# A change to a kernel

A Trainium2 kernel in raw Bass. Each change is traced through the code before it is run; then its result is given, and at the end why.

## The inputs

From the reference program:

~~~python
kernel_name = 'mk_sandwich_d1_jaxref_r4_f955a5'
~~~

The reference program's inputs, by name, type and shape:

~~~text
L0_attn_x: float32 [4, 1024, 256]
L0_attn_Wq: float32 [256, 512]
L0_attn_bq: float32 [512]
L0_attn_Wk: float32 [256, 512]
L0_attn_bk: float32 [512]
L0_attn_Wv: float32 [256, 512]
L0_attn_bv: float32 [512]
L0_attn_Wo: float32 [512, 256]
L0_attn_bo: float32 [256]
L0_attn_alpha: float32 [8, 64]
L0_attn_aug_param: float32 [1, 8, 64]
L0_attn_ln_scale: float32 [256]
L0_attn_ln_bias: float32 [256]
L0_ffn_slot_query: float32 [1, 16, 256]
L0_ffn_d_Wq: float32 [256, 256]
L0_ffn_d_Wk: float32 [256, 256]
L0_ffn_d_Wv: float32 [256, 256]
L0_ffn_d_Wo: float32 [256, 256]
L0_ffn_d_bq: float32 [256]
L0_ffn_d_bk: float32 [256]
L0_ffn_d_bv: float32 [256]
L0_ffn_d_bo: float32 [256]
L0_ffn_c_Wq: float32 [256, 256]
L0_ffn_c_Wk: float32 [256, 256]
L0_ffn_c_Wv: float32 [256, 256]
L0_ffn_c_Wo: float32 [256, 256]
L0_ffn_c_bq: float32 [256]
L0_ffn_c_bk: float32 [256]
L0_ffn_c_bv: float32 [256]
L0_ffn_c_bo: float32 [256]
L0_ffn_e_ln_g: float32 [16, 256]
L0_ffn_e_ln_b: float32 [16, 256]
L0_ffn_e_W1: float32 [16, 256, 1024]
L0_ffn_e_b1: float32 [16, 1024]
L0_ffn_e_Wg: float32 [16, 256, 1024]
L0_ffn_e_bg: float32 [16, 1024]
L0_ffn_e_W2: float32 [16, 1024, 256]
L0_ffn_e_b2: float32 [16, 256]
~~~

## The kernel

This version passes the check below. Parts that the changes do not touch are left out, as marked.

~~~python
import concourse.bass as bass
from concourse import mybir
from contextlib import ExitStack
F32 = mybir.dt.float32
F32R = mybir.dt.float32r
ALU = mybir.AluOpType
ACT = mybir.ActivationFunctionType
X = mybir.AxisListType.X
P = 128
B, S, D = 4, 1024, 256
KC = D // P
INNER, HEADS = 512, 8
CH = INNER // P
T = 512
TJ = T // P
HALVES = S // T
# ... lines 17 to 24 left out
RING = 3
# ... lines 26 to 50 left out
class Unit:
    def __init__(self, b, h):
        self.b, self.h, self.n = b, h, b * HALVES + h
    def next(self):
        return Unit(self.b, 1) if self.h == 0 else Unit(self.b + 1, 0)
    def prev(self):
        return Unit(self.b, 0) if self.h == 1 else Unit(self.b - 1, 1)
def build(nc, a, out):
    ctx = ExitStack()
    with ctx:
# ... lines 61 to 64 left out
        x1_dram = nc.dram_tensor("x1_scratch", (B, HALVES, P, TJ, D), F32).ap()
# ... lines 66 to 102 left out
        x, x_res = x_pair[:, 0], x_pair[:, 1]
# ... lines 104 to 114 left out
        xn2 = sb("xn2", [P, HALVES * TJ, D])
# ... lines 116 to 127 left out
        mv3 = sb("mv3", [P, TJ, 2])
        mv4 = sb("mv4", [P, TJ, 2])
        r1 = sb("r1", [P, 2, TJ])
        r2 = sb("r2", [P, 2, TJ])
        r3 = sb("r3", [P, 2, TJ])
        r4 = sb("r4", [P, 2, TJ])
# ... lines 134 to 142 left out
        ring = sb("ring", [P, RING, GROUP, 1024])
# ... lines 144 to 187 left out
        qh_in = late.rearrange("p (h m s) -> p h m s", h=2 * HALVES, m=HM)[:, 0:HALVES]
        x1_in = late2.rearrange("p (h j d) -> p h j d", h=2 * HALVES, d=D)[:, 0:HALVES]
# ... lines 190 to 200 left out
        x_in, xr_in = sem("x_in"), sem("xr_in")
# ... lines 202 to 204 left out
        piece_in = [sem(f"piece_in{i}") for i in range(RING)]
        qh_back = [sem("qh_back0"), sem("qh_back1")]
        x1_back = [sem("x1_back0"), sem("x1_back1")]
        consts_made, sel_split, tanh_alpha, rates_made = sem("consts_made"), sem("sel_split"), sem("tanh_alpha"), sem("rates_made")
        w_hi_made, w_lo_made, rows_hi, rows_lo, rows_zero, rows_twice = (
            sem("w_hi_made"), sem("w_lo_made"), sem("rows_hi"), sem("rows_lo"), sem("rows_zero"), sem("rows_twice"))
        fold_pe, fold_dve, m_hi_made, m_lo_made = sem("fold_pe"), sem("fold_dve"), sem("m_hi_made"), sem("m_lo_made")
        ln1_stats, ln1_rate, xn_made = sem("ln1_stats"), sem("ln1_rate"), sem("xn_made")
        t1_done, x_hi_made, x_lo_made = sem("t1_done"), sem("x_hi_made"), sem("x_lo_made")
# ... lines 214 to 219 left out
        gain_made, ln3_stats, ln3_rate, ln3_made = sem("gain_made"), sem("ln3_stats"), sem("ln3_rate"), sem("ln3_made")
        x1_made, ln4_stats, ln4_rate, xn2_made = sem("x1_made"), sem("ln4_stats"), sem("ln4_rate"), sem("xn2_made")
        t2_done, x2_hi_made, x2_lo_made = sem("t2_done"), sem("x2_hi_made"), sem("x2_lo_made")
        s_done, qp_done, s_made, qh_made = sem("s_done"), sem("qp_done"), sem("s_made"), sem("qh_made")
        smax_made, p_made, pn_made = sem("smax_made"), sem("p_made"), sem("pn_made")
        pt_done, pt_made, z_pair, zt_made = sem("pt_done"), sem("pt_made"), sem("z_pair"), sem("zt_made")
# ... lines 226 to 236 left out
        x_dram = a["L0_attn_x"].rearrange("b (h j p) d -> b h p j d", h=HALVES, j=TJ)
# ... lines 238 to 247 left out
        def _(sp):
            for _, name, n in VECTORS:
# ... lines 250 to 252 left out
                elif len(vector.shape) == 3:
                    vector = vector.rearrange("o h d -> (o h d)")
                first = at_row[name][0]
                sp.dma_start(vec_rows[first:first + n, :], vector.rearrange("(c p) -> c p", p=P)).then_inc(vec_in, 16)
# ... lines 257 to 259 left out
            sp.dma_start(x, x_dram[0, 0]).then_inc(x_in, 16)
            sp.dma_start(dwq, chunks(a["L0_ffn_d_Wq"])).then_inc(fold_in, 16)
            sp.dma_start(dwk, chunks(a["L0_ffn_d_Wk"])).then_inc(fold_in, 16)
            sp.dma_start(cwq, chunks(a["L0_ffn_c_Wq"])).then_inc(fold_in, 16)
            sp.dma_start(slot_in, a["L0_ffn_slot_query"].rearrange("o s d -> (o s) d")).then_inc(fold_in, 16)
            sp.dma_start(wo[:], chunks(a["L0_attn_Wo"])).then_inc(fold_in, 16)
            for i, name in enumerate(("L0_attn_bo", "L0_ffn_c_bo")):
                sp.dma_start(bias_rows[:, i], row(a[name], 1)).then_inc(small_in, 16)
            sp.dma_start(lns_r[:], row(a["L0_attn_ln_scale"])).then_inc(small_in, 16)
            sp.dma_start(lnb_r[:], row(a["L0_attn_ln_bias"])).then_inc(small_in, 16)
            sp.wait_ge(xn_made, 1)
            sp.dma_start(x, x_dram[0, 1]).then_inc(x_in, 16)
            def piece(g, k):
                w = a[("L0_ffn_e_W1", "L0_ffn_e_Wg", "L0_ffn_e_W2")[k // 2]]
# ... lines 274 to 285 stand in the diff
                if u.n is not None and not (isinstance(u.n, int) and u.n == HALVES * B - 1):
                    w = u.next()
                    sp.dma_start(x_res, x_dram[w.b, w.h]).then_inc(xr_in, 16)
                sp.wait_ge(qh_made, HM * (u.n + 1))
                sp.dma_start(qh_dram[u.b, :, :, u.h * T:(u.h + 1) * T], qh[:]).then_inc(qh_out, 16)
            def stage(b, first, last):
                for h in range(HALVES):
                    u = Unit(b, h)
# ... lines 294 to 306 stand in the diff
                sp.dma_start(dst, chunks(a["L0_ffn_" + name])).then_inc(late_in, 16)
            sp.dma_start(dbv_r, row(a["L0_ffn_d_bv"], 64)).then_inc(late_in, 16)
            sp.dma_start(dbo_r, row(a["L0_ffn_d_bo"], 64)).then_inc(late_in, 16)
            for b in range(B):
                rows = slice(b * NS, (b + 1) * NS)
                sp.dma_start(slot_r[rows, :], a["L0_ffn_slot_query"].rearrange("o s d -> (o s) d")).then_inc(late_in, 16)
                sp.dma_start(eg_r[rows, :], a["L0_ffn_e_ln_g"]).then_inc(late_in, 16)
                sp.dma_start(eb_r[rows, :], a["L0_ffn_e_ln_b"]).then_inc(late_in, 16)
            sp.wait_ge(wo_done, 2 * HALVES * B)
            sp.dma_start(b1t[:, 0], a["L0_ffn_e_b1"].rearrange("e (p c) -> p e c", p=P)).then_inc(late_in, 16)
            sp.dma_start(b1t[:, 1], a["L0_ffn_e_bg"].rearrange("e (p c) -> p e c", p=P)).then_inc(late_in, 16)
            def refill(g, k):
                sp.wait_ge(piece_used, PIECES * g + k + 1)
                piece(g if k < RING else g + 1, (k + RING) % PIECES)
# ... lines 321 to 323 left out
            for k in range(RING):
                refill(NS // GROUP - 1, k)
            sp.wait_ge(qh_out, 16 * HALVES * B)
            sp.wait_ge(x1_out, 16 * HALVES * B)
# ... lines 328 to 344 left out
            for h in range(HALVES):
# ... lines 346 to 357 left out
        def _(pool):
# ... lines 359 to 375 left out
            link(nc.gpsimd.affine_select(out=sel_raw, in_=sel_raw, compare_op=ALU.not_equal, fill=1.0, base=0,
                                         pattern=[[-2, CH], [-1, 2], [0, 64]], channel_multiplier=1))
            nc.gpsimd.affine_select(out=sel_raw, in_=sel_raw, compare_op=ALU.not_equal, fill=1.0, base=-32,
                                    pattern=[[-2, CH], [-1, 2], [0, 64]], channel_multiplier=1).then_inc(consts_made, 1)
            def rate(mv, r, n, ready, at, done):
                pool.wait_ge(ready, at)
                link(nc.gpsimd.tensor_tensor(r[:, 0, 0:n], mv[:, :, 1], minus_half[:, 0:n], ALU.pow))
                nc.gpsimd.tensor_tensor(r[:, 1, 0:n], mv[:, :, 0], r[:, 0, 0:n], ALU.mult).then_inc(done, 1)
            def q_state(u, c):
                pool.wait_ge(scan_made, CH * u.n + c + 1)
                nc.gpsimd.tensor_tensor(v[:, u.h, c], q[:, u.h, c], st[:, c % 2], ALU.mult).then_inc(qst_made, 1)
            def stage(b, first, last):
                for h in range(HALVES):
                    u = Unit(b, h)
# ... lines 390 to 407 stand in the diff
            pool.wait_ge(small_in, 16 * SMALL_LOADS)
            stage(0, True, False)
            with pool.Fori(1, B - 1) as b:
                own.enter(b - 1, POOL_OWN)
                stage(b, False, False)
                own.leave(B - 2)
            stage(B - 1, False, True)
            u = Unit(B - 1, 1)
            rate(mv2, r2, TJ, ln2_stats, u.n + 1, ln2_rate)
            rate(mv3, r3, TJ, ln3_stats, u.n + 1, ln3_rate)
            rate(mv4, r4, TJ, ln4_stats, u.n + 1, ln4_rate)
            pool.wait_ge(wo_done, 2 * HALVES * B)
            nc.gpsimd.memset(hcur, 0.0)
            nc.gpsimd.memset(at, 0.0).then_inc(pads_made, 1)
# ... lines 422 to 438 left out
            def f_turn(b):
                for i in range(PAIRS):
# ... lines 441 to 443 left out
                    if rated.there:
                        if rated.after(2):
                            pool.wait_ge(f_norm2, rated.n - 1)
                        rate(mv5[:, rated.i % 2], r5[:, rated.i % 2], 2, f_stats, rated.n + 1, f_rate)
# ... lines 448 to 458 left out
        def _(act):
# ... lines 460 to 462 left out
            nc.scalar.copy(sel[:], sel_raw.rearrange("r c a n -> r c (a n)")).then_inc(sel_split, 1)
# ... lines 464 to 472 left out
            def ln1(u):
                act.wait_ge(ln1_rate, u.n + 1)
                if not (isinstance(u.n, int) and u.n == 0):
                    act.wait_ge(t1_done, KC * u.n)
                for j in range(TJ):
                    ins = nc.scalar.activation(xn[:, j], x[:, j], ACT.Identity,
                                               bias=r1[:, 1, j:j + 1], scale=r1[:, 0, j:j + 1])
                ins.then_inc(xn_made, 1)
            def ln3(u):
                act.wait_ge(ln3_rate, u.n + 1)
                for j in range(TJ):
                    ins = nc.scalar.activation(o[:, j], o[:, j], ACT.Identity,
                                               bias=r3[:, 1, j:j + 1], scale=r3[:, 0, j:j + 1])
                ins.then_inc(ln3_made, 1)
# ... lines 487 to 492 left out
            def qv(u, c):
                act.wait_ge(q_done, CH * u.n + c + 1)
                if not (isinstance(u.b, int) and u.b == 0):
                    act.wait_ge(qst_made, CH * (u.n - 2) + c + 1)
                    act.wait_ge(inner_made, CH * (u.n - 2) + c + 1)
                nc.scalar.activation(q[:, u.h, c], bank[0][:], ACT.Identity, bias=bq_c[:, c:c + 1]).then_inc(q_made, 1)
                act.wait_ge(v_done, CH * u.n + c + 1)
                if not (isinstance(u.b, int) and u.b == 0):
                    act.wait_ge(wo_done, 2 * (u.n - 1))
                nc.scalar.activation(v[:, u.h, c], bank[2][:], ACT.Identity, bias=bv2[:, c:c + 1],
                                     scale=keep2[:, c:c + 1]).then_inc(v_made, 1)
            def tanh_q(u, c):
                act.wait_ge(q_made, CH * u.n + c + 1)
                if not (isinstance(u.n, int) and u.n == 0 and c < 2):
                    act.wait_ge(inner_made, CH * u.n + c - 1)
                nc.scalar.activation(th[:, c % 2], q[:, u.h, c], ACT.Tanh, scale=aug_half[:, c:c + 1]).then_inc(th_made, 1)
            def softmax_exp(u):
                act.wait_ge(cen_made, u.n + 1)
                nc.scalar.activation(att[:], att[:], ACT.Exp, scale=RECUR_SCALE).then_inc(exp_made, 1)
            def att_high(u):
                act.wait_ge(att_t_done, u.n + 1)
# ... lines 514 to 525 stand in the diff
                        act.wait_ge(pt_done, 4 * u.b)
                    nc.scalar.activation(sc[:, m, u.h * T:(u.h + 1) * T], bank[m][:], ACT.Identity,
                                         bias=m_bias[:, m:m + 1]).then_inc(s_made, 1)
                for m in range(HM):
                    act.wait_ge(qp_done, HM * u.n + m + 1)
                    if m == 0 and not (isinstance(u.n, int) and u.n == 0):
                        act.wait_ge(qh_out, 16 * u.n)
                    nc.scalar.activation(qh[:, m], bank[(2, 0)[m]][:], ACT.Identity,
                                         bias=cbq_c[:, m:m + 1]).then_inc(qh_made, 1)
            def slot_exp(b):
                act.wait_ge(smax_made, b + 1)
# ... lines 537 to 549 stand in the diff
                        .then_inc(zt_made, 1)
# ... lines 551 to 557 stand in the diff
                ins.then_inc(xn2_made, 1)
            def stage(b, first, last):
                for h in range(HALVES):
                    u = Unit(b, h)
                    ahead = not (last and h == 1)
                    p = None if first and h == 0 else u.prev()
                    with_slots = h == 1 and not first
                    softmax_exp(u)
                    if ahead:
                        qv(u.next(), 0)
                    att_high(u)
# ... lines 569 to 594 stand in the diff
            ln1(Unit(0, 1))
            for c in range(CH):
                qv(Unit(0, 0), c)
            x_high(Unit(0, 1))
            act.wait_ge(fold_pe, 3)
            nc.scalar.copy(m_hi[:], bank[6][:].rearrange("p (k n) -> p k n", k=KC)).then_inc(m_hi_made, 1)
            stage(0, True, False)
            with act.Fori(1, B - 1) as b:
                stage(b, False, False)
            stage(B - 1, False, True)
# ... lines 605 to 613 stand in the diff
                for k in range(KC):
                    ins = nc.scalar.copy(hcur[:, k, :, 0:B],
                                         ht[:, k, :, bass.ds(g * GROUP, GROUP)].rearrange("p b j -> p j b"))
                ins.then_inc(hcur_made, 1)
                act.wait_ge(piece_used, PIECES * g + 2)
                nc.scalar.copy(u_sb[:, 0:512], bank[0][:])
                nc.scalar.copy(u_sb[:, 512:1024], bank[1][:]).then_inc(u_out, 1)
                act.wait_ge(ug_made, g + 1)
                nc.scalar.activation(eug.rearrange("p w c j b -> p (w c j b)"),
                                     ug.rearrange("p w c j b -> p (w c j b)"), ACT.Exp, scale=-1.0).then_inc(eug_made, 1)
                act.wait_ge(piece_used, PIECES * g + 6)
                nc.scalar.copy(ysb, bank[0][:, 0:D]).then_inc(y_out, 1)
            act.wait_ge(vp_done, 1)
            for i in range(4):
# ... lines 628 to 662 left out
        def _(dve):
# ... lines 664 to 681 left out
            def ln1(u):
                dve.wait_ge(x_in, 16 * (u.n + 1))
                if not (isinstance(u.n, int) and u.n == 0):
                    dve.wait_ge(ln1_rate, u.n)
                moments(lambda j: x[:, j], mv1, EPS, ln1_stats)
            def x_low(u):
                for k in range(KC):
                    dve.wait_ge(x_hi_made, KC * u.n + k + 1)
                    nc.vector.tensor_tensor(x_lo[:, k], bank[3 + k][:], x_hi[:, k], ALU.subtract).then_inc(x_lo_made, 1)
            def q_times_k(u, c):
                dve.wait_ge(q_made, CH * u.n + c + 1)
                dve.wait_ge(k_done, CH * u.n + c + 1)
                if not (isinstance(u.n, int) and u.n == 0 and c < 2):
                    dve.wait_ge(sum_done, CH * u.n + c - 1)
                nc.vector.scalar_tensor_tensor(out=qk[:, c % 2], in0=bank[1][:], scalar=bk_c[:, c:c + 1],
                                               in1=q[:, u.h, c], op0=ALU.add, op1=ALU.mult).then_inc(qk_made, 1)
# ... lines 698 to 712 left out
            def recur(u, c):
                dve.wait_ge(spread_done, CH * u.n + c + 1)
                dve.wait_ge(v_made, CH * u.n + c + 1)
                nc.vector.tensor_tensor(v[:, u.h, c], bank[6 + c % 2][:], v[:, u.h, c], ALU.mult).then_inc(val_made, 1)
                dve.wait_ge(val_made, CH * u.n + c + 1)
                if not (isinstance(u.n, int) and u.n == 0 and c < 2):
                    dve.wait_ge(qst_made, CH * u.n + c - 1)
                initial = 0.0 if u.h == 0 else carry[:, c:c + 1]
                nc.vector.tensor_tensor_scan(st[:, c % 2], decay[:, c:c + 1].to_broadcast([P, T]), v[:, u.h, c],
                                             initial, ALU.mult, ALU.add).then_inc(scan_made, 1)
                if u.h == 0:
                    dve.wait_ge(scan_made, CH * u.n + c + 1)
                    link(nc.vector.tensor_copy(carry[:, c:c + 1], st[:, c % 2, T - 1:T]))
# ... lines 726 to 747 left out
            def ln3(u):
                dve.wait_ge(gain_made, u.n + 1)
                moments(lambda j: o[:, j], mv3, EPS, ln3_stats)
            def ln4(u):
                dve.wait_ge(ln3_made, u.n + 1)
                dve.wait_ge(xr_in, 16 * (u.n + 1))
                if not (isinstance(u.n, int) and u.n == 0):
                    dve.wait_ge(x1_out, 16 * u.n)
                    dve.wait_ge(xn2_made, u.n)
                nc.vector.tensor_tensor(x1[:], o[:], x_res, ALU.add).then_inc(x1_made, 1)
                dve.wait_ge(x1_made, u.n + 1)
                moments(lambda j: x1[:, j], mv4, EPS, ln4_stats)
            def x2_low(u):
                for k in range(KC):
                    dve.wait_ge(x2_hi_made, KC * u.n + k + 1)
                    nc.vector.tensor_tensor(x2_lo[:, k], bank[3 + k][:], x2_hi[:, k], ALU.subtract).then_inc(x2_lo_made, 1)
            def slot_max(b):
                dve.wait_ge(s_made, HM * HALVES * (b + 1))
                link(nc.vector.tensor_reduce(cmx[:], sc[:], X, ALU.max))
                nc.vector.tensor_scalar(cneg[:], cmx[:], -SCORE_SCALE, None, ALU.mult).then_inc(smax_made, 1)
            def slot_norm(b):
                dve.wait_ge(p_made, HM * (b + 1))
                link(nc.vector.reciprocal(crec[:], csum[:]))
                for m in range(HM):
                    nc.vector.tensor_scalar(sc[:, m], sc[:, m], crec[:, m:m + 1], None, ALU.mult).then_inc(pn_made, 1)
            def stage(b, first, last):
                for h in range(HALVES):
                    u = Unit(b, h)
                    ahead = not (last and h == 1)
                    p = None if first and h == 0 else u.prev()
                    with_slots = h == 1 and not first
                    softmax(u)
                    if p:
                        ln2(p)
                    if ahead:
                        q_times_k(u.next(), 0)
                    if p:
# ... lines 785 to 820 stand in the diff
            link(ins)
            nc.vector.memset(ones_parts[0:1, :].bitcast(F32), 1.0)
            nc.vector.memset(ones_parts[32:33, :].bitcast(F32), 1.0).then_inc(rows_zero, 1)
            dve.wait_ge(vec_turned, 1)
            nc.vector.tensor_copy(vec[:], bank[7][:, 0:VROWS]).then_inc(vec_made, 1)
            dve.wait_ge(tanh_alpha, 1)
            nc.vector.tensor_scalar(decay[:], alpha_c, 0.5, 0.5, ALU.mult, ALU.add)
            link(nc.vector.tensor_scalar(keep2[:], alpha_c, -1.0, 1.0, ALU.mult, ALU.add))
            nc.vector.tensor_tensor(bv2[:], bv_c, keep2[:], ALU.mult)
            nc.vector.tensor_scalar(aug_half[:], aug_c, 0.5, None, ALU.mult).then_inc(rates_made, 1)
            ln1(Unit(0, 0))
            for k in range(KC):
                dve.wait_ge(w_hi_made, k + 1)
                nc.vector.tensor_tensor(w_lo[:, k], w_raw[:, k], w_hi[:, k], ALU.subtract).then_inc(w_lo_made, 1)
# ... lines 835 to 837 left out
            nc.vector.tensor_tensor(bo_parts[32:33, :], bias_rows[:, 0], bo_parts[0:1, :], ALU.subtract).then_inc(rows_lo, 1)
            nc.vector.tensor_tensor(cbo_parts[32:33, :], bias_rows[:, 1], cbo_parts[0:1, :], ALU.subtract).then_inc(rows_lo, 1)
            dve.wait_ge(w_hi_made, KC + 1)
            nc.vector.tensor_tensor(cq_lo[:], cwq, cq_hi[:], ALU.subtract).then_inc(w_lo_made, 1)
            x_low(Unit(0, 0))
            ln1(Unit(0, 1))
            for c in range(CH):
                q_times_k(Unit(0, 0), c)
            x_low(Unit(0, 1))
# ... lines 847 to 858 left out
            nc.vector.tensor_tensor(m_lo[:], bank[6][:].rearrange("p (k n) -> p k n", k=KC), m_hi[:], ALU.subtract) \
                .then_inc(m_lo_made, 1)
# ... lines 861 to 866 left out
            u = Unit(B - 1, 1)
# ... lines 868 to 871 left out
            ln3(u)
            ln4(u)
            x2_low(u)
            slot_max(B - 1)
            slot_norm(B - 1)
# ... lines 877 to 972 left out
        def _(pe):
            def t1(u, prev):
                pe.wait_ge(xn_made, u.n + 1)
                for k in range(KC):
                    prev(k)
# ... lines 978 to 980 left out
            def project(dst, w_h, w_l, x_h, x_l, cols, done):
                n = 0
                for k in range(KC):
                    for w, r in ((w_h, x_h), (w_h, x_l), (w_l, x_h)):
                        ins = nc.tensor.matmul(dst, w[:, k, cols], r[:, k], start=n == 0, stop=n == 3 * KC - 1)
                        n += 1
                ins.then_inc(done, 1)
            def qkv(u, c, free):
                if c == 0:
                    pe.wait_ge(x_hi_made, KC * (u.n + 1))
                    pe.wait_ge(x_lo_made, KC * (u.n + 1))
                cols = slice(c * P, (c + 1) * P)
                for w, done in ((0, q_done), (1, k_done), (2, v_done)):
# ... lines 994 to 997 left out
                    project(bank[w][:], w_hi[:, :, w], w_lo[:, :, w], x_hi, x_lo, cols, done)
# ... lines 999 to 1012 left out
            def spread(u, c):
                if c == 0:
                    pe.wait_ge(att_lo_made, u.n + 1)
                if c >= 2:
                    pe.wait_ge(val_made, CH * u.n + c - 1)
                elif not (isinstance(u.n, int) and u.n == 0):
                    pe.wait_ge(ln2_made, u.n)
                nc.tensor.matmul(bank[6 + c % 2][:], sel[:, c], att_parts[:], start=True, stop=True) \
                    .then_inc(spread_done, 1)
            def out_project(u):
                pe.wait_ge(inner_made, CH * (u.n + 1))
                for p in range(2):
                    for j in (2 * p, 2 * p + 1):
                        for c in range(CH):
                            ins = nc.tensor.matmul(bank[6 + p][:, (j % 2) * D:(j % 2 + 1) * D],
                                                   v[:, u.h, c, j * P:(j + 1) * P], wo[:, c], start=c == 0, stop=False)
# ... lines 1029 to 1043 stand in the diff
                    ins.then_inc(t2_done, 1)
                pe.wait_ge(x2_hi_made, KC * (u.n + 1))
                pe.wait_ge(x2_lo_made, KC * (u.n + 1))
                late = isinstance(u.n, int) and u.n + 2 >= HALVES * B
                for m in range(HM):
                    if m == 0 and late:
                        pe.wait_ge(qh_made, HM * u.n)
                    elif m == 0:
                        pe.wait_ge(q_made, CH * (u.n + 3))
                    elif after_slots:
                        pe.wait_ge(zt_made, KC * u.b)
                    elif final:
                        pe.wait_ge(s_made, HM * u.n)
                    else:
                        pe.wait_ge(qk_made, CH * (u.n + 3))
                    project(bank[m][:], m_hi, m_lo, x2_hi, x2_lo, slice(m * P, (m + 1) * P), s_done)
                for m in range(HM):
                    if m == 1:
                        pe.wait_ge(s_made, HM * u.n + 1)
                    elif after_slots:
                        pe.wait_ge(zt_made, KC * u.b)
                    elif final:
                        pe.wait_ge(qh_made, HM * u.n)
                    else:
                        pe.wait_ge(v_made, CH * (u.n + 3))
                    project(bank[(2, 0)[m]][:], cq_hi, cq_lo, x2_hi, x2_lo, slice(m * P, (m + 1) * P), qp_done)
# ... lines 1070 to 1076 stand in the diff
                    for i in range(2):
                        for m in range(HM):
                            ins = nc.tensor.transpose(bank[3 + t % 2][:, i * HQ + m * P:i * HQ + (m + 1) * P],
                                                      sc[:, m, (2 * t + i) * P:(2 * t + i + 1) * P], ident[:])
                    ins.then_inc(pt_done, 1)
                def add(t):
                    pe.wait_ge(pt_made, 4 * b + t + 1)
                    if t == 0:
                        if ahead:
                            pe.wait_ge(qk_made, CH * (HALVES * b + 5))
                            pe.wait_ge(v_made, CH * (HALVES * b + 5))
                        else:
                            pe.wait_ge(s_made, HM * HALVES * (b + 1))
                            pe.wait_ge(qh_made, HM * (HALVES * b + 1) + 1)
                    for i in range(2):
                        for k in range(KC):
                            ins = nc.tensor.matmul(bank[1 + k][:, 0:HQ], xn2[:, 2 * t + i, k * P:(k + 1) * P], pt[:, t % 2, i],
                                                   start=t + i == 0, stop=t == 3 and i == 1)
                    ins.then_inc(z_pair, 1)
                turn(0)
                for t in range(4):
                    if t < 3:
                        turn(t + 1)
                    add(t)
            def stage(b, first, last):
                for h in range(HALVES):
                    u = Unit(b, h)
                    ahead = not (last and h == 1)
                    w = u.next()
                    head_sums(u, 3)
                    def banks012(i):
                        if first:
                            pe.wait_ge((q_made, qk_made, v_made)[i], CH * w.n)
                        elif i == 0:
                            pe.wait_ge(qh_made, HM * (w.n - 2))
                        elif i == 1:
                            pe.wait_ge(s_made, HM * (w.n - 2))
# ... lines 1114 to 1125 stand in the diff
                    if ahead:
                        qkv(w, 1, banks012)
                        head_sums(w, 0)
                    spread(u, 0)
                    spread(u, 1)
                    if ahead:
                        qkv(w, 2, banks012)
                        head_sums(w, 1)
                    spread(u, 2)
                    spread(u, 3)
                    if ahead:
                        qkv(w, 3, banks012)
# ... lines 1138 to 1148 stand in the diff
            t1(Unit(0, 0), lambda k: None)
            pe.wait_ge(w_lo_made, KC)
            for c in range(CH):
                qkv(Unit(0, 0), c, lambda i: None)
                if c:
                    head_sums(Unit(0, 0), c - 1)
            t1(Unit(0, 1), lambda k: pe.wait_ge(x_lo_made, k + 1))
            pe.wait_ge(fold_in, 16 * FOLD_LOADS)
            pe.wait_ge(small_in, 16 * SMALL_LOADS)
            for k in range(KC):
                nc.tensor.transpose(bank[7][:, k * NS:(k + 1) * NS], slot_in[:, k * P:(k + 1) * P], ident[0:NS, 0:NS])
            for m in range(HM):
                for k in range(KC):
                    ins = nc.tensor.transpose(bank[6][:, m * D + k * P:m * D + (k + 1) * P], dwk[:, k, m * P:(m + 1) * P], ident[:])
# ... lines 1163 to 1168 left out
            ins.then_inc(fold_pe, 1)
            pe.wait_ge(fold_dve, 2)
            for k in range(KC):
                for m in range(HM):
                    nc.tensor.matmul(bank[6][:, k * HQ + m * P:k * HQ + (m + 1) * P], wkt[:, m, k * P:(k + 1) * P], qbd[:, m],
                                     start=True, stop=True)
            for m in range(HM):
                ins = nc.tensor.matmul(bank[7][:, m:m + 1], qbd[:, m], dbk_c[:, m:m + 1], start=True, stop=True)
            ins.then_inc(fold_pe, 1)
            pe.wait_ge(m_lo_made, 1)
            pe.wait_ge(rows_lo, 2)
            pe.wait_ge(w_lo_made, KC + 1)
            pe.wait_ge(sel_split, 1)
            stage(0, True, False)
# ... lines 1183 to 1189 stand in the diff
            pe.wait_ge(qh_made, HM * HALVES * B)
            for h in range(MH):
                for k in range(KC):
                    ins = nc.tensor.matmul(bank[0][0:64, h * 16:(h + 1) * 16], zt[:, k, h].rearrange("p b q -> p (b q)"),
                                           d_wv[:, k, h * 16:(h + 1) * 16], start=k == 0, stop=k == KC - 1)
            ins.then_inc(c_pe, 1)
            pe.wait_ge(c_dve, 1)
            for k in range(KC):
                ins = nc.tensor.transpose(bank[1][:, k * 64:(k + 1) * 64], vo[:, k * P:(k + 1) * P], ident[0:64, 0:64])
            ins.then_inc(c_pe, 1)
            pe.wait_ge(c_dve, 2)
            for k in range(KC):
                ins = nc.tensor.matmul(bank[2][0:64, 0:D], vot[:, k], d_wo[:, k], start=k == 0, stop=k == KC - 1)
            ins.then_inc(c_pe, 1)
# ... lines 1204 to 1210 left out
            with pe.Fori(0, NS // GROUP) as g:
                pe.wait_ge(hcur_made, g + 1)
                for k in range(PIECES):
# ... lines 1214 to 1221 left out
                    pe.wait_ge(piece_in[k % RING], (g * 2 + (k // RING + 1)) * 16)
                    if k < 4:
                        for n in range(2):
                            for j in range(GROUP):
                                ins = nc.tensor.matmul(bank[2 * (k // 2) + n][32 * j:32 * j + 32, :], hcur[:, part(k), j],
                                                       ring[:, k % RING, j, n * 512:(n + 1) * 512],
                                                       start=k % 2 == 0, stop=k % 2 == 1, tile_position=(0, 32 * j))
                    else:
                        for c in range(4):
                            for j in range(GROUP):
                                cc = part(k) * 4 + c
                                ins = nc.tensor.matmul(bank[0][32 * j:32 * j + 32, 0:D], at[:, cc, j],
                                                       ring[:, k % RING, j, c * D:(c + 1) * D],
# ... lines 1235 to 1314 left out
~~~

## The check

Each version is built for the chip and then run in the instruction-level simulator with its race detector on. The run must end, and the outputs must be finite and agree with the reference within bounds. A version can fail by a data race, a semaphore race, a deadlock, NaN or inf, wrong values, a read of memory that it has not written, or a refusal by the build. The simulator fills memory that was never written with NaN and refuses most reads of bytes that still belong to an earlier tile.

## Change 1, to the kernel above

~~~diff
--- before.py
+++ after.py
@@ -274,12 +274,7 @@
                 src = w.rearrange("(g j) (p r) n -> g p j (r n)", j=GROUP, p=P)[g]
                 sp.dma_start(ring[:, k % RING], src[:, :, part(k) * 1024:(part(k) + 1) * 1024]) \
                     .then_inc(piece_in[k % RING], 16)
-            sp.wait_ge(w_lo_made, KC + 1)
-            sp.wait_ge(m_lo_made, 1)
-            sp.wait_ge(sel_split, 1)
-            sp.wait_ge(rows_lo, 2)
-            for k in range(RING):
-                piece(0, k)
+            sp.dma_start(x_res, x_dram[0, 0]).then_inc(xr_in, 16)
             def stored(u):
                 sp.wait_ge(x1_made, u.n + 1)
                 sp.dma_start(x1_dram[u.b, u.h], x1[:]).then_inc(x1_out, 16)
@@ -294,13 +289,21 @@
                     if not last:
                         sp.wait_ge(xn_made, u.n + 2)
                         sp.dma_start(x, x_dram[b + 1, h]).then_inc(x_in, 16)
-                    if not (first and h == 0):
+                    if first and h == 0:
+                        sp.wait_ge(w_lo_made, KC + 1)
+                        sp.wait_ge(m_lo_made, 1)
+                        sp.wait_ge(sel_split, 1)
+                        sp.wait_ge(rows_lo, 2)
+                        piece(0, 0)
+                    else:
                         stored(u.prev())
-            sp.dma_start(x_res, x_dram[0, 0]).then_inc(xr_in, 16)
+                        if first:
+                            piece(0, 1)
             stage(0, True, False)
             with sp.Fori(1, B - 1) as b:
                 stage(b, False, False)
             stage(B - 1, False, True)
+            piece(0, 2)
             stored(Unit(B - 1, 1))
             sp.wait_ge(inner_made, CH * HALVES * B)
             for dst, name in ((d_wv, "d_Wv"), (d_wo, "d_Wo"), (c_wk, "c_Wk"), (c_wv, "c_Wv"), (c_wo, "c_Wo")):
@@ -390,18 +393,17 @@
                     p = None if first and h == 0 else u.prev()
                     if p:
                         rate(mv2, r2, TJ, ln2_stats, p.n + 1, ln2_rate)
+                        rate(mv3, r3, TJ, ln3_stats, p.n + 1, ln3_rate)
+                    q_state(u, 0)
+                    q_state(u, 1)
+                    if p:
+                        rate(mv4, r4, TJ, ln4_stats, p.n + 1, ln4_rate)
+                    q_state(u, 2)
+                    q_state(u, 3)
                     if not last:
                         w = Unit(b + 1, h)
                         pool.wait_ge(xn_made, w.n)
                         rate(mv1, r1, TJ, ln1_stats, w.n + 1, ln1_rate)
-                    q_state(u, 0)
-                    q_state(u, 1)
-                    if p:
-                        rate(mv3, r3, TJ, ln3_stats, p.n + 1, ln3_rate)
-                    q_state(u, 2)
-                    q_state(u, 3)
-                    if p:
-                        rate(mv4, r4, TJ, ln4_stats, p.n + 1, ln4_rate)
             rate(mv1, r1, TJ, ln1_stats, 1, ln1_rate)
             pool.wait_ge(xn_made, 1)
             rate(mv1, r1, TJ, ln1_stats, 2, ln1_rate)
@@ -514,12 +516,13 @@
                 if not (isinstance(u.n, int) and u.n == 0):
                     act.wait_ge(spread_done, CH * u.n)
                 nc.scalar.copy(att_parts[0:HEADS, :], bank[5][0:HEADS, :]).then_inc(att_hi_made, 1)
-            def project(u):
+            def x2_high(u):
                 for k in range(KC):
                     act.wait_ge(t2_done, KC * u.n + k + 1)
                     if k == 0 and not (isinstance(u.n, int) and u.n == 0):
                         act.wait_ge(qp_done, HM * u.n)
                     nc.scalar.copy(x2_hi[:, k], bank[3 + k][:]).then_inc(x2_hi_made, 1)
+            def projected(u):
                 for m in range(HM):
                     act.wait_ge(s_done, HM * u.n + m + 1)
                     if m == 0 and u.h == 0 and not (isinstance(u.b, int) and u.b == 0):
@@ -537,13 +540,14 @@
                 for m in range(HM):
                     nc.scalar.activation(sc[:, m], sc[:, m], ACT.Exp, bias=cneg[:, m:m + 1], scale=SCORE_SCALE,
                                          accum_out=csum[:, m:m + 1]).then_inc(p_made, 1)
-            def slots(b):
-                for t in range(4):
+            def slot_weights(b, steps):
+                for t in steps:
                     act.wait_ge(pt_done, 4 * b + t + 1)
                     if t >= 2:
                         act.wait_ge(z_pair, 4 * b + t - 1)
                     nc.scalar.copy(pt[:, t % 2], bank[3 + t % 2][:].rearrange("p (t n) -> p t n", t=2)) \
                         .then_inc(pt_made, 1)
+            def slot_sums(b):
                 act.wait_ge(z_pair, 4 * b + 4)
                 for k in range(KC):
                     nc.scalar.copy(zt[:, k, :, b, :], bank[1 + k][:, 0:HQ].rearrange("p (h q) -> p h q", q=NS)) \
@@ -551,7 +555,7 @@
             def ln4(u):
                 act.wait_ge(ln4_rate, u.n + 1)
                 if u.h == 0 and not (isinstance(u.b, int) and u.b == 0):
-                    act.wait_ge(z_pair, 4 * u.b)
+                    act.wait_ge(z_pair, 4 * u.b - 2)
                 for j in range(TJ):
                     ins = nc.scalar.activation(xn2[:, u.h * TJ + j], x1[:, j], ACT.Identity,
                                                bias=r4[:, 1, j:j + 1], scale=r4[:, 0, j:j + 1])
@@ -569,26 +573,32 @@
                     if ahead:
                         qv(u.next(), 1)
                     tanh_q(u, 0)
+                    if p:
+                        ln3(p)
                     tanh_q(u, 1)
-                    if not last:
-                        ln1(Unit(b + 1, h))
+                    if ahead:
+                        qv(u.next(), 2)
                     if with_slots:
                         slot_exp(b - 1)
                     if ahead:
-                        qv(u.next(), 2)
+                        qv(u.next(), 3)
+                    if with_slots:
+                        slot_weights(b - 1, (0, 1))
+                    if p:
+                        ln4(p)
                     tanh_q(u, 2)
+                    if with_slots:
+                        slot_weights(b - 1, (2, 3))
+                        slot_sums(b - 1)
+                    tanh_q(u, 3)
                     if p:
-                        ln3(p)
-                    if ahead:
-                        qv(u.next(), 3)
-                    tanh_q(u, 3)
-                    if with_slots:
-                        slots(b - 1)
+                        x2_high(p)
+                    if not last:
+                        ln1(Unit(b + 1, h))
+                    if p:
+                        projected(p)
                     if not last:
                         x_high(Unit(b + 1, h))
-                    if p:
-                        ln4(p)
-                        project(p)
             act.wait_ge(rates_made, 1)
             ln1(Unit(0, 0))
             x_high(Unit(0, 0))
@@ -605,9 +615,11 @@
             u = Unit(B - 1, 1)
             ln3(u)
             ln4(u)
-            project(u)
+            x2_high(u)
+            projected(u)
             slot_exp(B - 1)
-            slots(B - 1)
+            slot_weights(B - 1, range(4))
+            slot_sums(B - 1)
             act.wait_ge(pads_made, 1)
             act.wait_ge(c_dve, 5)
             with act.Fori(0, NS // GROUP) as g:
@@ -785,36 +797,35 @@
                         dve.wait_ge(ln2_stats, p.n + 1)
                         ln2_gain(p)
                     att_low(u)
-                    if not last:
-                        ln1(Unit(b + 1, h))
                     if p:
                         ln2_shift(p)
+                        ln3(p)
                     if ahead:
                         q_times_k(u.next(), 1)
                     if with_slots:
                         slot_max(b - 1)
                     recur(u, 0)
+                    recur(u, 1)
+                    if ahead:
+                        q_times_k(u.next(), 2)
+                    if with_slots:
+                        slot_norm(b - 1)
                     if p:
-                        ln3(p)
-                    recur(u, 1)
+                        ln4(p)
                     inner(u, 0)
                     if ahead:
-                        q_times_k(u.next(), 2)
+                        q_times_k(u.next(), 3)
                     recur(u, 2)
+                    recur(u, 3)
                     inner(u, 1)
-                    if with_slots:
-                        slot_norm(b - 1)
-                    recur(u, 3)
                     if p:
-                        ln4(p)
+                        x2_low(p)
+                    if not last:
+                        ln1(Unit(b + 1, h))
                     inner(u, 2)
-                    if ahead:
-                        q_times_k(u.next(), 3)
                     inner(u, 3)
                     if not last:
                         x_low(Unit(b + 1, h))
-                    if p:
-                        x2_low(p)
             nc.vector.memset(att_parts[:].bitcast(F32), 0.0)
             for t in (ones_parts, bo_parts, cbo_parts):
                 ins = nc.vector.memset(t[:].bitcast(F32), 0.0)
@@ -1029,15 +1040,15 @@
                         ins = nc.tensor.matmul(bank[6 + p][:, (j % 2) * D:(j % 2 + 1) * D], ones_parts[:], bo_parts[:],
                                                start=False, stop=True)
                     ins.then_inc(wo_done, 1)
-            def slot_scores(u, t1_ahead, after_slots, final):
+            def slot_scores(u, after_slots, final):
                 pe.wait_ge(xn2_made, u.n + 1)
                 for k in range(KC):
-                    if t1_ahead:
-                        pe.wait_ge(x_lo_made, KC * (u.n + 3) + k + 1)
-                    elif after_slots:
+                    if after_slots:
                         pe.wait_ge(pt_made, 4 * u.b - 1 + k)
+                    elif final:
+                        pe.wait_ge(x2_lo_made, KC * (u.n - 1) + k + 1)
                     else:
-                        pe.wait_ge(x2_lo_made, KC * (u.n - 1) + k + 1)
+                        pe.wait_ge(x_lo_made, KC * (u.n + 2) + k + 1)
                     for j in range(TJ):
                         ins = nc.tensor.transpose(bank[3 + k][:, j * P:(j + 1) * P],
                                                   xn2[:, u.h * TJ + j, k * P:(k + 1) * P], ident[:])
@@ -1070,7 +1081,9 @@
             def slots(b, ahead):
                 pe.wait_ge(pn_made, HM * (b + 1))
                 def turn(t):
-                    if t < 2:
+                    if t < 2 and ahead:
+                        pe.wait_ge(x_lo_made, KC * (HALVES * b + 4) + t + 1)
+                    elif t < 2:
                         pe.wait_ge(x2_lo_made, KC * (HALVES * b + 1) + t + 1)
                     else:
                         pe.wait_ge(pt_made, 4 * b + t - 1)
@@ -1114,12 +1127,10 @@
                         else:
                             pe.wait_ge(qh_made, HM * (w.n - 3) + 1)
                     def banks34(k):
-                        if first:
+                        if first and h == 0:
                             pe.wait_ge(x_lo_made, KC * (u.n + 1) + k + 1)
-                        elif h == 0:
-                            pe.wait_ge(x2_lo_made, KC * (u.n - 2) + k + 1)
                         else:
-                            pe.wait_ge(pt_made, 4 * b - 1 + k)
+                            pe.wait_ge(x2_lo_made, KC * (u.n - 1) + k + 1)
                     if ahead:
                         qkv(w, 0, banks012)
                     att_transpose(u)
@@ -1138,11 +1149,11 @@
                         head_sums(w, 2)
                     if h == 1 and not first:
                         slots(b - 1, ahead)
+                    if not (first and h == 0):
+                        slot_scores(u.prev(), h == 1 and not first, False)
                     if not last:
                         t1(Unit(b + 1, h), banks34)
                     out_project(u)
-                    if not (first and h == 0):
-                        slot_scores(u.prev(), not last, h == 1 and not first, False)
             pe.wait_ge(consts_made, 1)
             pe.wait_ge(vec_in, 16 * len(VECTORS))
             nc.tensor.transpose(bank[7][:, 0:VROWS], vec_rows, ident[0:VROWS, 0:VROWS]).then_inc(vec_turned, 1)
@@ -1183,7 +1194,7 @@
             with pe.Fori(1, B - 1) as b:
                 stage(b, False, False)
             stage(B - 1, False, True)
-            slot_scores(Unit(B - 1, 1), False, False, True)
+            slot_scores(Unit(B - 1, 1), False, True)
             slots(B - 1, False)
             pe.wait_ge(late_in, 16 * LATE_LOADS)
             pe.wait_ge(zt_made, KC * B)
~~~

### Trace

**Step 1. The diff, hunk by hunk.**
- SP preamble: the first `x_res` load moves to just after the early `xn_made` wait. Four waits and the three ring pieces leave.
- SP stage: those waits and `piece(0, 0)` enter (0,0); `piece(0, 1)` enters (0,1); `piece(0, 2)` follows the last stage.
- Pool: mv3 goes before `q_state(u, 0)`, mv4 between states 1 and 2, mv1 last.
- ACT: `project` and `slots` are split in two; the `z_pair` wait in `ln4` becomes `4 * u.b - 2`; stage reordered.
- ACT tail: the same split functions.
- DVE stage: `ln1` moves late; `ln3`, `ln4`, `slot_norm`, `x2_low` move early.
- PE: new waits for banks 3 and 4 in `slot_scores`, `turn`, `banks34`; `slot_scores` moves before `t1`.

**Step 2. Did SP lose a guard on the ring?** The four waits now precede `piece(0, 0)` in stage (0,0), and pieces 1 and 2 follow on the same queue. Each piece increments its own `piece_in[k]`, and the first `refill` comes later. The x load of (1,0) now precedes those waits but keeps `sp.wait_ge(xn_made, u.n + 2)`, which is 2, so unit 1 has left x.

**Step 3. May the early `x_res` load overwrite anything?** `x, x_res = x_pair[:, 0], x_pair[:, 1]` are disjoint halves, and the first printed reader is DVE `ln4(Unit(0,0))` behind `xr_in` 16. Later reloads follow `x1_made`. Whether a setup view shares `x_pair` lies in omitted lines; no printed line shows one.

**Step 4. Banks 3 and 4 on PE, first trips.** Stage (0,0): `t1(2)` waits `x_lo_made` KC·1+k+1, the consumer of `t1(1)`. Stage (0,1): `slot_scores(0)` waits KC·2+k+1, the consumer of `t1(2)`; then `t1(3)` waits `x2_lo_made` KC·0+k+1, the consumer of those transposes. Each count names the immediately preceding occupant.

**Step 5. Banks 3 and 4, middle and last trips.** Stage (2,0), u=4: scores of unit 3 wait `x_lo` of unit 5, which stage (1,1) transposed. `t1(6)` waits `x2_lo` of 3.
Stage (2,1): `slots(1, True)` turns 0 and 1 wait KC·6+t+1, the `x_lo` of unit 6. Turns 2 and 3 wait `pt_made` 4b+1 and 4b+2. `slot_scores(4)` waits 4·2−1+k = 7, 8, the copies of t=2 (bank 3) and t=3 (bank 4). `t1(7)` waits `x2_lo` of 4.
Stage (3,0): scores of 5 wait `x_lo` of 7. Stage (3,1): `slots(2, False)` waits `x2_lo` of 5, right because no t1 ran since. The final scores of 7 wait `x2_lo` of 6, and final slots wait `x2_lo` of 7.

**Step 6. Banks 0, 1, 2.** Projections still follow all four `qkv(w, c)` and any slots. In stage (2,1), `add(0)` waits `qk_made` and `v_made` CH·7, all of unit 6. Scores of 4 wait `q_made` CH·7 for bank 0 and `zt_made` KC·2 for banks 1 and 2. In (3,1), scores of 6 are late: `qh_made` HM·6 covers unit 5 in bank 0. The next `qkv` waits `qh_made` HM·(w.n−2), the last scored unit: for w=3 that is HM·1, unit 0.

**Step 7. Is `4 * u.b - 2` too weak for xn2?** In stage (2,1), `ln4` of (2,0) writes rows 0..3 of `xn2` after `z_pair` 6. Slots(1) gives counts 5..8 for t=0..3 and reads rows 2t+i. Count 6 means t=0 and 1, rows 0..3, have been read. The increment sits on a matmul, and the Trainium skill states that matmuls complete in program order, so earlier reads are also complete. Rows 4..7 belong to the other half. For h=1 there is no wait, but ACT passed `z_pair` 4b+4 in the previous `slot_sums`.

**Step 8. Can the reordered stage deadlock? Trace (2,1).**
- DVE reaches `ln3(p)` before any recurrence, so Pool's mv3 is served before `q_state(u, 0)`. `recur(u, 3)` needs `qst_made` CH·u.n+2, which Pool gives before mv4. The `ln4` statistics precede `inner(u, 0)`, so mv4 is served too.
- `slot_norm` waits for `slot_exp`, behind `qv(w, 2)`; of the spreads, its projection on PE needs 0 and 1 only.
- `q_times_k(w, 3)` follows `ln4` and `inner(u, 0)`. `add(0)` needs it, while neither predecessor needs slots.
- ACT `ln4` needs `add(1)`; that needs `pt_made` for t=0,1, copied just before. `tanh_q(u, 2)` needs `inner(u, 0)`, already ahead on DVE.
- `slot_scores` needs `ln4`; `x2_high` follows `slot_sums` and `tanh_q(u, 3)`, the latter needing `inner(u, 1)`, which precedes `x2_low`.

No cycle so far.

**Step 9. The end of that stage.** PE at the second q projection waits `s_made`, given by `projected`, which sits behind ACT `ln1`. That needs `ln1_rate`, after Pool's `q_state(u, 3)` and DVE `ln1`. DVE `ln1` follows `x2_low`, whose input PE transposed before waiting. Only afterwards does PE reach `t1`, and `x_high` stands after `projected`. `out_project` needs `inner(u, 3)`, whose tanh was already issued. SP has loaded x for unit u+2 before `stored(p)` waits. The chain ends in work already issued.

**Step 10. Scratch reuse by moved operations.** `mv3` is rewritten after DVE has seen the earlier `ln3_made` in `ln4`, hence after Pool read it. `mv4` and x1 have `xn2_made` and `x1_out`. `r1` keeps `pool.wait_ge(xn_made, w.n)`. `sc` half 0 is overwritten after `pt_done` 4b. `x2_hi` waits `qp_done`; `x2_low` follows `x2_hi_made`. `pt` slots t<2 follow ACT's earlier `z_pair` wait. Each overwrite has an ordered reader.

**Step 11. Tails.** SP's last `stored` gets `x1_made` 8 from DVE's tail. ACT's tail calls x2_high, projected, exp, weights, sums, in the old order. Pool's tail still rates all three of unit 7.

**Step 12. Forecast.** No printed line gives a cycle or an unordered overwrite. The riskiest new access is the early write of half 0 of `xn2` while slots are still running, and `act.wait_ge(z_pair, 4 * u.b - 2)` closes it. Residual doubt lies in omitted views over `x_pair` and omitted waits in `inner` and `ln2`. The version is expected to pass.

Verdict before the run: it passes the check (chance of passing: 83 in 100).

### Result

The version passed the check.

## Why change 1 passed

A near version deadlocked:

~~~text
DeadlockException: Deadlock detected!
simulate(): machine quiescent with 28 timeline(s) still parked — deadlock:
  core 0 I-1166: parked on SemWait { wait: SyncWait { sync_type: semaphore, id: 182, ant_name: Some("z_pair"), wait_mode: sem_ge_reg, wait_value: None, wait_reg: Some("Activation_tmp_1163") }, receive_overhead_ns: 8 }
  core 0 I-158: parked on SemWait { wait: SyncWait { sync_type: semaphore, id: 176, ant_name: Some("qh_made"), wait_mode: sem_ge_reg, wait_value: None, wait_reg: Some("SP_tmp_155") }, receive_overhead_ns: 0 }
[cut]
~~~

From that version to this one:

~~~diff
--- before.py
+++ after.py
@@ -556,5 +556,5 @@
                 act.wait_ge(ln4_rate, u.n + 1)
                 if u.h == 0 and not (isinstance(u.b, int) and u.b == 0):
-                    act.wait_ge(z_pair, 4 * u.b)
+                    act.wait_ge(z_pair, 4 * u.b - 2)
                 for j in range(TJ):
                     ins = nc.scalar.activation(xn2[:, u.h * TJ + j], x1[:, j], ACT.Identity,
~~~

The weak point is ACT's own order in a stage with `h == 1`. `slot_weights(b - 1, (0, 1))` runs first, then `ln4(p)`, and only then `slot_weights(b - 1, (2, 3))`. PE's `add(t)` waits `pt_made` 4·(b−1)+t+1, so before `ln4` finishes `z_pair` can reach only 4b−2.

The near version waited for `4 * u.b` there. At the first such stage, `b = 1`, that asks for 4 while PE can give only 2. The missing copies stand behind the wait on the same queue, and ScalarE's queue is strict FIFO. The message shows an Activation wait on `z_pair` with a register value, as a wait in the `Fori` body would have. SP parked on `qh_made` is likely its downstream: `projected(p)` never runs.

The old kernel also waited `4 * u.b`, but its `slots(b - 1)` ran wholly before `ln4(p)`. The weaker wait also protects the data. For `u.h == 0`, `ln4` writes rows 0 to 3 of `xn2`, `add(t)` reads rows 2t and 2t+1, and matmuls complete in program order, as the Trainium skill states. So 4b−2 means rows 0 to 3 have been read. The code and that order decide the case.

The trace in hindsight. The forecast was right. Step 7 decided the data side: for b = 2 the count 6 covers t = 0 and 1, hence rows 0 to 3. Step 8 decided progress: `ln4` needs `add(1)`, whose `pt_made` copies stand just before it on ACT. It did not spell out that the old value 4b would wait on copies behind it.

Step 3 left views over `x_pair` open, and step 12 left waits in `inner` and `ln2` open. The pass shows no fault from them in the simulator; a run on a chip is not run.

To carry over. When one engine's loop is split so that another operation stands between its parts, recount every wait in that operation against what the earlier part alone can release, and check that the lower count still covers the rows being overwritten.
